# A change to a kernel

A Trainium2 kernel in raw Bass. Each change is traced through the code before it is run; then its result is given, and at the end why.

## The inputs

From the reference program:

~~~python
kernel_name = 'mk_decoder_preln_d2_seqx_r4_e06c68'
~~~

The reference program's inputs, by name, type and shape:

~~~text
x: float32 [16, 128, 256]
ctx_1024: float32 [16, 128, 256]
L0_attn_w_q: float32 [256, 1024]
L0_attn_w_k: float32 [256, 1024]
L0_attn_w_v: float32 [256, 1024]
L0_attn_w_u: float32 [1024, 256]
L0_attn_b_u: float32 [256]
L0_xattn_in_proj_w: float32 [768, 256]
L0_xattn_in_proj_b: float32 [768]
L0_xattn_out_proj_w: float32 [256, 256]
L0_xattn_out_proj_b: float32 [256]
L0_ffn_gamma: float32 [256]
L0_ffn_beta: float32 [256]
L0_ffn_w_q: float32 [2048, 256]
L0_ffn_keys: float32 [8, 64, 2, 128]
L0_ffn_key_in: float32 [4096, 256]
L0_ffn_key_out: float32 [4096, 256]
L1_attn_Wq: float32 [256, 256]
L1_attn_bq: float32 [256]
L1_attn_Wk: float32 [256, 256]
L1_attn_bk: float32 [256]
L1_attn_Wv: float32 [256, 256]
L1_attn_bv: float32 [256]
L1_attn_Wo: float32 [256, 256]
L1_attn_bo: float32 [256]
L1_attn_g: float32 [16]
L1_attn_Wg1: float32 [128, 256]
L1_attn_bg1: float32 [128]
L1_attn_Wg2: float32 [16, 128]
L1_attn_bg2: float32 [16]
L1_xattn_W: float32 [256, 256]
L1_xattn_b: float32 [256]
L1_ffn_gate_w: float32 [16, 256]
L1_ffn_expert_bias: float32 [16]
L1_ffn_w_gate: float32 [16, 256, 256]
L1_ffn_w_up: float32 [16, 256, 256]
L1_ffn_w_down: float32 [16, 256, 256]
L1_ffn_shared_gate_w: float32 [256, 256]
L1_ffn_shared_up_w: float32 [256, 256]
L1_ffn_shared_down_w: float32 [256, 256]
~~~

## The kernel

This version passes the check below. Parts that the changes do not touch are left out, as marked.

~~~python
from contextlib import ExitStack
import concourse.bass as bass
from concourse import mybir
P = 128
D = 256
KD = D // P
NB = 16
PAIRS = NB // 2
NH = 16
UNITS = 8
LN_EPS = 1e-5
NEG = -1.0e30
# ... lines 13 to 22 left out
        self.sem, self.per = sem, per
    def at(self, i, k):
        return self.per * i + k + 1
class Chain:
    def __init__(self, sem, per=None, ahead=0):
        self.sem, self.per, self.ahead, self.i, self.k = sem, per, ahead, 0, 0
# ... lines 29 to 44 left out
        sem = self.ctx.enter_context(self.nc.semaphore(f"{self.tag}_{name}"))
# ... lines 46 to 51 left out
        for sem in self.sems:
# ... lines 53 to 105 left out
    def transposed(self, pe, bank, ident, n, one=None):
# ... lines 107 to 112 left out
class HeadAttention:
    def __init__(self, s, head_dim, ident, mask, attnT, gated=False, vector_copies=()):
# ... lines 115 to 117 left out
        self.rows = 64 if head_dim == 64 else 32
# ... lines 119 to 170 left out
        before = self.probT_ready[u % 2]
# ... lines 172 to 179 left out
    def pe_weighted(self, pe, i, u, par, v_ap):
# ... lines 181 to 185 left out
        for j in range(4):
            h = 4 * g + j
            shared = self.rows == 32
            row = 64 * (h % 2) if not shared else 32 * ((h % self.tile_heads) // 2)
            col = (h // self.tile_heads) % (2 * self.chunk_units if not shared else 2)
            last = pe.matmul(self.out_bank[row:row + self.rows, col * P:(col + 1) * P], v_ap(par, b, h),
# ... lines 192 to 201 left out
    def on_pe(self, pe, i, par, scores, v_ap, before, after):
        for u in range(UNITS):
# ... lines 204 to 211 left out
            after(u)
# ... lines 213 to 234 left out
    def on_act(self, act, i, before, after):
        for u in range(UNITS):
# ... lines 237 to 243 left out
            after(u)
# ... lines 245 to 248 left out
    def on_dve(self, dve, i, par, before, after, gate=None):
        self.links.begin(i)
        for u in range(UNITS):
# ... lines 252 to 264 left out
            after(u)
# ... lines 266 to 268 left out
def stage_causal_attention(nc, x, ident, ones_row, ident_bf, mask_bf, half_mask, x_in, w_q, w_k, w_v, w_u, b_u):
# ... lines 270 to 275 left out
    with ExitStack() as ctx:
        s = Scope(nc, ctx, "a0")
        w_nat = s.sb("w_nat", [P, 3, KD, HW])
        w = [s.sb(f"w_{part}", [P, 3, KD, HW], F32R) for part in ("high", "low")]
        wu = s.sb("wu", [P, MT, D])
        bu = s.sb("bu", [P, D])
        xnT = [s.sb(f"xnT_{part}", [P, KD, 2 * P], F32R) for part in ("high", "low")]
# ... lines 283 to 318 left out
        def _(pe):
            def produce(n, r):
# ... lines 321 to 325 left out
                elif r < 10:
                    which = 0 if r < 6 else 1
                    for m in range(2):
                        t = 2 * ((r - 2) % 4) + m
                        for k in range(KD):
                            last = split_product(pe, bank[:, m * 256:(m + 1) * 256],
                                                 [part[:, which, k, t * P:(t + 1) * P] for part in w],
                                                 [part[:, k, :] for part in xnT], k == 0, k == KD - 1)
                else:
                    b, half = (r - 10) // 2, (r - 10) % 2
                    for k in range(KD):
                        last = split_product(pe, bank[:, :], [part[:, k, b * P:(b + 1) * P] for part in xnT],
                                             [part[:, 2, k, half * 512:(half + 1) * 512] for part in w],
# ... lines 339 to 362 left out
            for i, par in pairs_by_two(pe):
# ... lines 364 to 370 left out
                def after(u):
                    if u == 0 and exists(i + 1):
                        ring.wait_slot(pe, i + 1, 0)
                        ring.wait_slot(pe, i + 1, 1)
                    for r in AFTER.get(u, ()):
                        produce(i + 1, r)
                att.on_pe(pe, i, par, scores, head_values, before, after)
# ... lines 378 to 432 left out
        def _(dve):
# ... lines 434 to 454 left out
            for i, par in pairs_by_two(dve):
# ... lines 456 to 458 left out
                def after(u):
                    if u == 3:
                        ln.statistics(dve, i + 2)
                    if u == 5:
                        ln.apply(dve, i + 2)
                    if u == 7:
                        before(UNITS)
                att.on_dve(dve, i, par, before, after)
# ... lines 467 to 480 left out
        self.bank = [s.ps(f"ring{n}", [P, 512]) for n in range(2)]
# ... lines 482 to 507 left out
class Turner:
# ... lines 509 to 518 left out
    def on_pe(self, pe):
        for n, (blocks, _) in enumerate(self.jobs):
            pe.wait_ge(self.copied[n % 2], n // 2)
            at = 0
            for b in blocks:
                rows = b.shape[0]
                last = pe.transpose(self.banks[n % 2][:, at:at + rows], b, self.ident[0:rows, 0:rows])
                at += rows
# ... lines 527 to 555 left out
def token_major(pe, dst, rows, w):
    for k in range(KD):
        last = pe.matmul(dst, rows(k), w(k), start=(k == 0), stop=(k == KD - 1))
    return last
def stage_chunked_attention(nc, x, ident, ones_row, ident_bf, mask_bf, head_mask, ctx_in, w_in, b_in, w_out, b_out):
    HD = D // NH
    NQ, NK, NV, NO = 0, D, 2 * D, 3 * D
    SLOTS = 5
    AFTER = {0: (2, 3), 7: (4,), 8: (0, 1)}
    with ExitStack() as ctx:
# ... lines 566 to 623 left out
        def _(pe):
# ... lines 625 to 664 left out
            for i, par in pairs_by_two(pe):
# ... lines 666 to 673 left out
                def after(u):
                    if u == 0 and exists(i + 1):
                        ring.wait_slot(pe, i + 1, 0)
                        ring.wait_slot(pe, i + 1, 1)
                    for r in AFTER.get(u, ()):
                        produce(i + (1 if r >= 2 else 2), r)
                att.on_pe(pe, i, par, scores, head_values, before, after)
                after(UNITS)
# ... lines 682 to 710 left out
        def _(dve):
# ... lines 712 to 735 left out
            for i, par in pairs_by_two(dve):
# ... lines 737 to 740 left out
                def after(u):
                    if u == 1:
                        ln.statistics(dve, i + 2)
                    if u == 2:
                        ln.apply(dve, i + 2)
                    if u == 7:
                        before(UNITS)
                att.on_dve(dve, i, par, before, after)
# ... lines 749 to 754 left out
        self.bank = [s.ps(f"ring{n}", [P, 512]) for n in range(2)]
# ... lines 756 to 758 left out
        bank, count = self.slot[name][0], 0
# ... lines 760 to 772 left out
        bank = self.slot[name][0]
# ... lines 774 to 778 left out
        bank = self.slot[name][0]
# ... lines 780 to 784 left out
        bank = self.slot[name][0]
        eng.wait_ge(self.emptied[bank].sem, self._count(i, ahead, name) + 1)
def stage_gated_attention(nc, x, ident, head_mask, w_q, b_q, w_k, b_k, w_v, b_v, w_o, b_o, g_in, w_g1, b_g1, w_g2, b_g2):
# ... lines 788 to 792 left out
    with ExitStack() as ctx:
# ... lines 794 to 848 left out
        residual = [s.counting(f"residual{n}", 1) for n in range(2)]
# ... lines 850 to 901 left out
        def _(pe):
# ... lines 903 to 936 left out
            def scores(n, b, first=False):
                for half in range(2):
# ... lines 939 to 941 left out
                    for t in range(KD):
                        for m in range(2):
                            rows = slice(64 * half + 32 * m, 64 * half + 32 * m + 32)
                            last = pe.matmul(score[half][:, m, t * 2 * P:(t + 1) * 2 * P], kT[rows, b, t, :],
                                             qM[rows, b, t, :, :].rearrange("p a q -> p (a q)"), start=True, stop=True,
                                             skip_group_check=True)
                    last.then_inc(scored.sem, 1)
            def weigh(i, b, par):
                pe.wait_ge(exp_ready.sem, exp_ready.at(i, 2 * b + 2))
                pe.wait_ge(residual[b].sem, residual[b].at(i, 0))
# ... lines 952 to 1051 left out
        def _(dve):
# ... lines 1053 to 1098 left out
            def add_residual(i, b):
# ... lines 1100 to 1102 left out
                dve.tensor_tensor(tile, out[b][:, 0:D], tile, ALU.add).then_inc(residual[b].sem, 1)
# ... lines 1104 to 1333 left out
def stage_product_keys(nc, x, ident, gamma, beta, w_q, keys, key_in, key_out):
    H, NK, TOP = 8, 64, 8
    KW = P
    R = NK // 2
# ... lines 1338 to 1340 left out
    HALF = P // 2
    W_SCALE = 4096.0
    GT = 16
    GU = HALF // GT
    with ExitStack() as ctx:
        s = Scope(nc, ctx, "f")
        hT = s.sb("hT", [P, KD, TOKENS])
        kiT = [s.sb(f"kiT_{part}", [P, KD, SPLIT, P], F32R) for part in ("high", "low")]
        kiT_rest = s.sb("kiT_rest", [P, KD, R - SPLIT, P])
        ko = s.sb("ko", [P, R, D])
        gel = s.sb("gel", [P, R, 2 * P])
# ... lines 1352 to 1354 left out
        with ExitStack() as prep_ctx:
# ... lines 1356 to 1368 left out
            for k in range(KD):
                for r in range(0, R, 4):
                    blocks = [gel[:, r + j, k * P:(k + 1) * P] for j in range(4)]
                    if r < SPLIT:
                        turner.jobs.append((blocks, [part[:, k, r:r + 4, :].rearrange("p r c -> p (r c)") for part in kiT]))
# ... lines 1374 to 1391 left out
            def _(sp):
# ... lines 1393 to 1397 left out
                for b in range(2):
                    sp.dma_start(gel[b * NK:(b + 1) * NK, :, :],
                                 key_in.rearrange("(i r b) d -> b i r d", r=R, b=2)[b]).then_inc(in_loaded, 16)
                for b in range(2):
                    sp.dma_start(ko[b * NK:(b + 1) * NK, :, :],
                                 key_out.rearrange("(i r b) d -> b i r d", r=R, b=2)[b]).then_inc(kept, 16)
# ... lines 1404 to 1478 left out
        hT_pair = [s.sb(f"hT_pair_{part}", [P, KD, 2 * P], F32R) for part in ("high", "low")]
# ... lines 1480 to 1495 left out
        code_twice = s.sb("code_twice", [P, 2, HALF, 2], F16)
        w_twice = s.sb("w_twice", [P, 2, HALF, 2], F16)
        row_hot = s.sb("row_hot", [P, HALF, P], F16)
        col_hot = s.sb("col_hot", [P, 2, HALF, R], F16)
        sim_bank = [s.ps(f"sim{n}", [P, 512]) for n in range(2)]
        act_bank = [s.ps(f"act{n}", [P, 512]) for n in range(2)]
        g_bank = [s.ps(f"g{n}", [P, 512]) for n in range(2)]
        out_bank = s.ps("out", [P, 2, D])
        turn_bank = s.ps("turn", [P, 512])
        iota_made = s.sem("iota_made")
        iota_ready = s.sem("iota_ready")
        xb_ready = s.sem("xb_ready")
        sims_ready = s.sem("sims_ready")
        sims_used = s.counting("sims_used", 1)
        weight_in = s.sem("weight_in")
        weight_exp = s.sem("weight_exp")
        codes_ready = s.sem("codes_ready")
        codes_turned = s.counting("codes_turned", 1)
        codes_copied = s.counting("codes_copied", 1)
        hot_ready = s.sem("hot_ready")
        col_ready = s.counting("col_ready", 1)
        g_ready = [s.counting(f"g_ready{q}", GU) for q in range(2)]
        h_high = s.sem("h_high")
        h_low = s.sem("h_low")
        g_used = [s.counting(f"g_used{q}", GU) for q in range(2)]
        act_ready = [s.sem(f"act_ready{q}") for q in range(2)]
        act_used = [s.counting(f"act_used{q}", R // 4) for q in range(2)]
        out_ready = s.counting("out_ready", 2)
        out_used = [s.counting(f"out_used{t}", 1) for t in range(2)]
        PICK_LINKS, HOT_LINKS = 11, 3
        first_links = Chain(s.sem("first_links"))
        links = Chain(s.sem("links"), 2 * (PICK_LINKS + HOT_LINKS))
        block = s.block()
        @block.gpsimd
        def _(pool):
            pool.iota(ints[:, :], pattern=[[1, P]], base=0, channel_multiplier=0).then_inc(iota_made, 1)
        def weight_bank(m, q):
            return (g_bank if m % 2 == 0 else act_bank)[q]
        def batch_norm(act, n):
            if not exists(n):
                return
            for k in range(KD):
                last = act.activation(xbT[:, k, :], hT[:, k, bass.ds(n * 2 * P, 2 * P)], ACT.Identity,
                                      bias=bn_shift[:, k:k + 1], scale=bn_scale[:, k:k + 1])
            last.then_inc(xb_ready, 1)
            act.copy(hT_pair[0][:, :, :], hT[:, :, bass.ds(n * 2 * P, 2 * P)]).then_inc(h_high, 1)
        @block.tensor
        def _(pe):
            def similarities(i, t, step):
                if not exists(i):
                    return
                n = 2 * i + t
                ax, k = step // 2, step % 2
                if step == 0:
                    pe.wait_ge(xb_ready, i + 1)
                    pe.wait_ge(sims_used.sem, sims_used.at(n, 0))
                last = pe.matmul(sim_bank[ax][:, :], xbT[:, k, t * P:(t + 1) * P],
                                 fused[:, k, ax * 512:(ax + 1) * 512], start=(k == 0), stop=(k == KD - 1))
                if step == 3:
                    last.then_inc(sims_ready, 1)
            def turn_codes(i, t):
                if not exists(i):
                    return
                n = 2 * i + t
                pe.wait_ge(codes_ready, n + 1)
                pe.wait_ge(codes_copied.sem, codes_copied.at(n, 0))
                for m in range(3):
                    last = pe.transpose(turn_bank[:, m * P:(m + 1) * P],
                                        codes[:, m, :, :].rearrange("p a n -> p (a n)"), ident[:, :])
                last.then_inc(codes_turned.sem, 1)
            for step in range(4):
                similarities(0, 0, step)
            pe.wait_ge(kept, 32)
            for i in pairs_but_last(pe):
                def activations(u):
                    q = u % 2
                    pe.wait_ge(act_used[q].sem, act_used[q].at(i, u // 2))
                    for j in range(2):
                        for k in range(KD):
                            dst, r = act_bank[q][:, j * 2 * P:(j + 1) * 2 * P], 2 * u + j
                            if r < SPLIT:
                                last = split_product(pe, dst, [part[:, k, r, :] for part in kiT],
                                                     [part[:, k, :] for part in hT_pair], k == 0, k == KD - 1)
                            else:
# ... lines 1580 to 1615 stand in the diff
                    if u == 1:
# ... lines 1617 to 1627 stand in the diff
                if not exists(i):
                    return
                n = 2 * i + t
                act.wait_ge(weight_in, n + 1)
                act.activation(weight[:, :, :], weight[:, :, :], ACT.Exp).then_inc(weight_exp, 1)
            batch_norm(act, 0)
            exponentials(0, 0)
            for i in pairs_but_last(act):
                act.wait_ge(out_ready.sem, out_ready.at(i, 0))
                for u in range(16):
                    q = u % 2
                    act.wait_ge(act_ready[q], 8 * i + u // 2 + 1)
                    act.activation(gel[:, 2 * u:2 * u + 2, :].rearrange("p r t -> p (r t)"), act_bank[q][:, :],
                                   ACT.Gelu).then_inc(act_used[q].sem, 1)
                    if u == 13:
                        exponentials(i, 1)
                act.wait_ge(sims_ready, 2 * i + 2)
                batch_norm(act, i + 1)
                exponentials(i + 1, 0)
        @block.vector
        def _(dve):
            def choose(chain, i, t):
                if not exists(i):
                    return
                n = 2 * i + t
                dve.wait_ge(sims_ready, n + 1)
                dve.memset(spare[:, :], 0.0)
                for ax in range(2):
                    for h in range(H):
                        last = dve.max(best[:, ax, h, :], sim_bank[ax][:, h * NK:(h + 1) * NK])
                chain.link(dve, last)
                dve.memset(spare[:, :], 0.0)
                for ax in range(2):
                    for h in range(H):
                        last = dve.max_index(best_key[:, ax, h, :], best[:, ax, h, :],
                                             sim_bank[ax][:, h * NK:(h + 1) * NK])
                last.then_inc(sims_used.sem, 1)
                chain.link(dve, dve.tensor_tensor(
                    sums[:, :, :, :], best[:, 0, :, :].unsqueeze(3).broadcast_to([P, H, TOP, TOP]),
                    best[:, 1, :, :].unsqueeze(2).broadcast_to([P, H, TOP, TOP]), ALU.add))
                dve.memset(spare[:, :], 0.0)
                for h in range(H):
                    last = dve.max(pick[:, h, :], sums[:, h, :, :].rearrange("p a b -> p (a b)"))
                chain.link(dve, last)
                dve.tensor_tensor(weight[:, :, :], pick[:, :, :], pick[:, :, 0:1].broadcast_to([P, H, TOP]),
                                  ALU.subtract).then_inc(weight_in, 1)
                for h in range(H):
                    last = dve.max_index(pick_at[:, h, :], pick[:, h, :], sums[:, h, :, :].rearrange("p a b -> p (a b)"))
                chain.link(dve, last)
                dve.tensor_single_scalar(rank[:, 0, :], pick_at[:, :, :].rearrange("p h k -> p (h k)"), 3,
                                         ALU.logical_shift_right)
                chain.link(dve, dve.tensor_single_scalar(rank[:, 1, :], pick_at[:, :, :].rearrange("p h k -> p (h k)"), 7,
                                                         ALU.bitwise_and))
                chain.link(dve, dve.tensor_tensor(
                    match[:, :, :, :].rearrange("p a n k -> p (a n) k"),
                    rank[:, :, :].rearrange("p a n -> p (a n)").unsqueeze(2).broadcast_to([P, 2 * PICKS, TOP]),
                    iota[:, 0:TOP].unsqueeze(1).broadcast_to([P, 2 * PICKS, TOP]), ALU.is_equal))
                mv4 = match[:, :, :, :].rearrange("p a (h n) k -> p (a h) n k", h=H)
                chain.link(dve, dve.tensor_tensor(
                    mv4, mv4, best_key[:, :, :, :].rearrange("p a h k -> p (a h) k").unsqueeze(2)
                    .broadcast_to([P, 2 * H, TOP, TOP]), ALU.mult))
                with nc.allow_low_precision(reason="one key below 64 and seven zeros: exact"):
                    chain.link(dve, dve.tensor_reduce(index[:, :, :].rearrange("p a n -> p (a n)"),
                                                      match[:, :, :, :].rearrange("p a n k -> p (a n) k"), AX.X, ALU.add))
                dve.tensor_scalar(high[:, 0, :], index[:, 1, :], 1, 6, ALU.bitwise_and, ALU.logical_shift_left)
                chain.link(dve, dve.tensor_single_scalar(high[:, 1, :], index[:, 1, :], 1, ALU.logical_shift_right))
                dve.wait_ge(codes_turned.sem, codes_turned.at(n, 0))
                for d in range(2):
                    dve.tensor_tensor(codes[:, 0, d, :], high[:, 0, :], index[:, 0, :], ALU.add)
                    dve.tensor_copy(codes[:, 1, d, :], high[:, 1, :])
                dve.wait_ge(weight_exp, n + 1)
                chain.link(dve, dve.tensor_reduce(weight_sum[:, :], weight[:, :, :], AX.X, ALU.add))
                chain.link(dve, dve.reciprocal(weight_sum[:, :], weight_sum[:, :]))
                for d in range(2):
                    last = dve.scalar_tensor_tensor(
                        codes[:, 2, d, :].rearrange("p (h k) -> p h k", h=H), weight[:, :, :], W_SCALE,
                        weight_sum[:, :].unsqueeze(2).broadcast_to([P, H, TOP]), ALU.mult, ALU.mult)
                last.then_inc(codes_ready, 1)
            def one_hot(chain, i, t):
                if not exists(i):
                    return
                n = 2 * i + t
                dve.wait_ge(codes_turned.sem, codes_turned.at(n, 1))
                dve.wait_ge(g_ready[1].sem, g_ready[1].at(n, 0))
                turned = turn_bank[:, 0:3 * P].rearrange("p (m a t) -> p m a t", m=3, a=2)
                halves = [slice(q * HALF, (q + 1) * HALF) for q in range(2)]
                for q, rows in enumerate(halves):
                    dve.tensor_copy(code_twice[rows, :, :, :],
                                    turned[rows, 0:2, q, :].unsqueeze(3).broadcast_to([HALF, 2, HALF, 2]))
                    last = dve.tensor_copy(w_twice[rows, 0, :, :],
                                           turned[rows, 2, q, :].unsqueeze(2).broadcast_to([HALF, HALF, 2]))
                chain.link(dve, last)
                for q, rows in enumerate(halves):
                    last = dve.tensor_tensor(w_twice[rows, 1, :, :],
                                             turned[rows, 2, q, :].unsqueeze(2).broadcast_to([HALF, HALF, 2]),
                                             w_twice[rows, 0, :, :], ALU.subtract)
                last.then_inc(codes_copied.sem, 1)
                def by_twos(hot):
                    return hot.rearrange("p t (c d) -> p t c d", d=2)
                def per_token(twice, width):
                    return twice.unsqueeze(2).broadcast_to([P, HALF, width // 2, 2])
                def numbers(width):
                    return iota_half[:, 0:width].rearrange("p (c d) -> p c d", d=2).unsqueeze(1) \
                        .broadcast_to([P, HALF, width // 2, 2])
                chain.link(dve, dve.tensor_tensor(by_twos(col_hot[:, 1, :, :]), per_token(code_twice[:, 1, :, :], R), numbers(R),
                                                  ALU.is_equal))
                dve.wait_ge(codes_copied.sem, codes_copied.at(n, 1))
                chain.link(dve, dve.tensor_tensor(by_twos(col_hot[:, 0, :, :]), by_twos(col_hot[:, 1, :, :]),
                                                  per_token(w_twice[:, 0, :, :], R), ALU.mult))
                last = dve.tensor_tensor(by_twos(col_hot[:, 1, :, :]), by_twos(col_hot[:, 1, :, :]),
                                         per_token(w_twice[:, 1, :, :], R), ALU.mult)
# ... lines 1739 to 1745 stand in the diff
                for m in range(GU):
                    for q in range(2):
                        t0 = t * P + q * HALF + GT * m
                        g = gel[:, :, t0:t0 + GT]
# ... lines 1750 to 1755 stand in the diff
                dve.tensor_tensor(xb, out_bank[:, t, :], xb, ALU.add).then_inc(out_used[t].sem, 1)
            dve.wait_ge(iota_made, 1)
            dve.tensor_copy(iota_half[:, :], ints[:, :]).then_inc(iota_ready, 1)
            dve.tensor_copy(iota[:, :], ints[:, :]).then_inc(iota_ready, 1)
            dve.wait_ge(iota_ready, 2)
            def split_pair(i):
                if exists(i):
                    dve.wait_ge(h_high, i + 1)
                    dve.tensor_tensor(hT_pair[1][:, :, :], hT[:, :, bass.ds(i * 2 * P, 2 * P)], hT_pair[0][:, :, :],
                                      ALU.subtract).then_inc(h_low, 1)
            split_pair(0)
            choose(first_links, 0, 0)
            for i in pairs_but_last(dve):
                links.begin(i)
                one_hot(links, i, 0)
                choose(links, i, 1)
# ... lines 1772 to 1779 stand in the diff
                    links.end()
def stage_experts(nc, x, ident, ones_row, gate_w, gate_b, w_gate, w_up, w_down, s_gate, s_up, s_down):
    NE = 16
    TOP = 8
    ROUTE_SCALE = 2.826
    HID = 256
    TOKENS = NB * P
    GROUP = 512
    GROUPS = TOKENS // GROUP
    TAKEN = -3.0e38
    with ExitStack() as ctx:
        s = Scope(nc, ctx, "m")
        gw = s.sb("gw", [NE, D])
        gwT = s.sb("gwT", [P, KD, NE])
        gb_row = s.sb("gb_row", [1, NE])
        gate_bias = s.sb("gate_bias", [P, NE])
        xnT_pair = [s.sb(f"xnT_pair{n}", [P, KD, 2 * P]) for n in range(2)]
        xnT = [s.sb(f"xnT_{part}", [P, KD, TOKENS], F32R) for part in ("high", "low")]
        score = s.sb("score", [P, NB, NE])
        chosen_by = s.sb("chosen_by", [P, NB, NE])
        top = s.sb("top", [P, NB, TOP])
        left = s.sb("left", [P, NB, NE])
        total = s.sb("total", [P, NB])
        combine = s.sb("combine", [P, NB, NE + 1])
        w_nat = s.sb("w_nat", [P, 6, D])
        wT = [[s.sb(f"wT{n}_{part}", [P, 3, KD, HID], F32R) for part in ("high", "low")] for n in range(2)]
        silu = s.sb("silu", [P, 2, GROUP])
        act_up = s.sb("act_up", [P, 2, GROUP])
        hidden = [s.sb(f"hidden_{part}", [P, 2, 2, GROUP], F32R) for part in ("high", "low")]
        ln = LayerNorm(s, x)
        gate_bank = [s.ps(f"gate{n}", [P, GROUP]) for n in range(2)]
        up_bank = [s.ps(f"up{n}", [P, GROUP]) for n in range(2)]
        y_bank = [s.ps(f"y{n}", [P, 2 * D]) for n in range(2)]
        turn_bank = s.ps("turn", [P, 512])
        first_turn_banks = (turn_bank, *y_bank)
        route_bank = s.ps("route", [P, 512])
        loaded = s.sem("loaded")
        gate_T = s.sem("gate_T")
        gate_T_copied = s.sem("gate_T_copied")
        ones_set = s.sem("ones_set")
        pair_turned = s.counting("pair_turned", 1)
        pair_copied = s.counting("pair_copied", 1)
        pair_high = s.counting("pair_high", 1)
        pair_low = s.counting("pair_low", 1)
        logits_ready = s.counting("logits_ready", 1)
        logits_exp = s.sem("logits_exp")
        w_loaded = s.sem("w_loaded")
        w_turned = s.counting("w_turned", 3)
        w_high = s.counting("w_high", 3)
        w_low = s.counting("w_low", 3)
        gate_ready = [s.counting(f"gate_ready{n}", GROUPS) for n in range(2)]
        up_ready = [s.counting(f"up_ready{n}", GROUPS) for n in range(2)]
        silu_ready = [s.counting(f"silu_ready{n}", GROUPS) for n in range(2)]
        product_ready = [s.counting(f"product_ready{n}", GROUPS) for n in range(2)]
        high_ready = [s.counting(f"high_ready{n}", GROUPS) for n in range(2)]
        low_ready = [s.counting(f"low_ready{n}", GROUPS) for n in range(2)]
        y_ready = [s.counting(f"y_ready{n}", GROUPS) for n in range(2)]
        y_added = [s.counting(f"y_added{n}", GROUPS) for n in range(2)]
        route_links = Chain(s.sem("route_links"))
        block = s.block()
        def wait(eng, signal, i, k):
            eng.wait_ge(signal.sem, signal.at(i, k))
        @block.sync
        def _(sp):
            sp.dma_start(gw[:, :], gate_w).then_inc(loaded, 16)
            sp.dma_start(gb_row[:, :], gate_b.rearrange("(a d) -> a d", a=1)).then_inc(loaded, 16)
            def load(parts):
                for m, w in enumerate(parts):
                    sp.dma_start(w_nat[:, 2 * m:2 * m + 2, :], w.rearrange("(t p) n -> p t n", p=P)).then_inc(w_loaded, 16)
            load((s_gate, s_up, s_down))
            with sp.Fori(1, NE + 1) as e:
                wait(sp, w_turned, e, 0)
                load([w[bass.ds(e - 1, 1), :, :].rearrange("a o n -> (a o) n") for w in (w_gate, w_up, w_down)])
            sp.wait_ge(w_loaded, 48 * (NE + 1))
        @block.gpsimd
        def _(pool):
            ln.setup(pool)
            pool.memset(combine[:, :, 0:1], 1.0).then_inc(ones_set, 1)
            with pool.Fori(0, PAIRS) as n:
                ln.root(pool, n)
# ... lines 1860 to 1866 left out
        def turn_weights(pe, e, m, bank=turn_bank):
# ... lines 1868 to 1875 left out
        def expert_on_pe(pe, e, par, last_one=False):
            wait(pe, w_low, e, 3)
            def projection(bank, which, g, m):
                for k in range(KD):
                    last = split_product(pe, bank[:, :], [w[:, which, k, m * P:(m + 1) * P] for w in wT[par]],
                                         [part[:, k, g * GROUP:(g + 1) * GROUP] for part in xnT], k == 0, k == KD - 1)
# ... lines 1882 to 1887 left out
            def down(g):
                for m in range(2):
                    wait(pe, low_ready[m], e, g + 1)
                for n in range(2):
                    wait(pe, y_added[n], e, g)
                    for t in range(2):
                        for k in range(2):
                            at = (2 * n + t) * P
                            last = split_product(pe, y_bank[n][:, t * D:(t + 1) * D],
                                                 [part[:, g % 2, k, at:at + P] for part in hidden],
# ... lines 1898 to 1973 left out
        def _(dve):
# ... lines 1975 to 1983 left out
            def low_part(i):
                wait(dve, pair_high, i, 1)
                high, low = (part[:, :, i * 2 * P:(i + 1) * 2 * P] for part in xnT)
# ... lines 1987 to 2146 left out
~~~

## The check

Each version is built for the chip and then run in the instruction-level simulator with its race detector on. The run must end, and the outputs must be finite and agree with the reference within bounds. A version can fail by a data race, a semaphore race, a deadlock, NaN or inf, wrong values, a read of memory that it has not written, or a refusal by the build. The simulator fills memory that was never written with NaN and refuses most reads of bytes that still belong to an earlier tile. The race detector takes semaphore waits and drains, with what follows from them, as order. Queue order serves between TensorE's matmuls and transposes, except in the row-tile case below; on another engine it does not order a compute instruction's write after an earlier compute instruction's read, whatever the distance. It also counts as data races, when nothing orders them, two engines on one PSUM bank and 32-partition quadrant, reads included; two matmuls from different row tiles of one tiling mode into one bank and quadrant; and two Pool instructions in which different Q7 cores both read or both write the same 16 partitions, the cores being counted from each operand's start partition. A wait on an engine's compute instruction covers its earlier compute instructions. Most reads of SBUF or PSUM bytes last written under another tensor's name are refused, padding included.

## Change 1, to the kernel above

~~~diff
--- before.py
+++ after.py
@@ -1580,36 +1580,42 @@
                                 last = pe.matmul(dst, kiT_rest[:, k, r - SPLIT, :], hT[:, k, bass.ds(i * 2 * P, 2 * P)],
                                                  start=(k == 0), stop=(k == KD - 1))
                     last.then_inc(act_ready[q], 1)
-                def weights(t):
+                def start_weights(t):
                     n = 2 * i + t
                     pe.wait_ge(hot_ready, n + 1)
                     pe.wait_ge(col_ready.sem, col_ready.at(n, 1))
                     for q in range(2):
                         pe.wait_ge(act_used[q].sem, act_used[q].at(i, R // 4))
-                    for m in range(GU):
-                        for q in range(2):
-                            if m >= 2:
-                                pe.wait_ge(g_used[q].sem, g_used[q].at(n, m - 1))
-                        for j in range(GT):
-                            for part in range(2):
-                                for q in range(2):
-                                    rows = slice(q * HALF, (q + 1) * HALF)
-                                    last = pe.matmul(weight_bank(m, q)[:, j * R:(j + 1) * R], row_hot[rows, GT * m + j, :],
-                                                     col_hot[rows, part, GT * m + j, :],
-                                                     start=(part == 0), stop=(part == 1))
-                                    if j == GT - 1 and part == 1:
-                                        last.then_inc(g_ready[q].sem, 1)
-                        if t == 0:
-                            similarities(i + 1, 0, m)
-                def outputs(t):
+                def weight_group(t, m):
+                    n = 2 * i + t
+                    for q in range(2):
+                        if m >= 2:
+                            pe.wait_ge(g_used[q].sem, g_used[q].at(n, m - 1))
+                    for j in range(GT):
+                        for part in range(2):
+                            for q in range(2):
+                                rows = slice(q * HALF, (q + 1) * HALF)
+                                last = pe.matmul(weight_bank(m, q)[:, j * R:(j + 1) * R], row_hot[rows, GT * m + j, :],
+                                                 col_hot[rows, part, GT * m + j, :],
+                                                 start=(part == 0), stop=(part == 1))
+                                if j == GT - 1 and part == 1:
+                                    last.then_inc(g_ready[q].sem, 1)
+                def outputs(t, between):
                     n = 2 * i + t
                     for q in range(2):
                         pe.wait_ge(g_used[q].sem, g_used[q].at(n, GU))
                     pe.wait_ge(out_used[t].sem, out_used[t].at(i, 0))
                     for r in range(R):
+                        between(r)
                         last = pe.matmul(out_bank[:, t, :], gel[:, r, t * P:(t + 1) * P], ko[:, r, :],
                                          start=(r == 0), stop=(r == R - 1))
                     last.then_inc(out_ready.sem, 1)
+                def second_weights(r):
+                    if r == 24:
+                        start_weights(1)
+                        weight_group(1, 0)
+                    if r == 28:
+                        weight_group(1, 1)
                 pe.wait_ge(h_low, i + 1)
                 for u in range(16):
                     activations(u)
@@ -1617,11 +1623,16 @@
                         turn_codes(i, 0)
                     if 4 <= u < 8:
                         similarities(i, 1, u - 4)
-                weights(0)
+                start_weights(0)
+                for m in range(GU):
+                    weight_group(0, m)
+                    similarities(i + 1, 0, m)
                 turn_codes(i, 1)
-                outputs(0)
-                weights(1)
-                outputs(1)
+                outputs(0, second_weights)
+                weight_group(1, 2)
+                weight_group(1, 3)
+                pe.wait_ge(out_used[0].sem, out_used[0].at(i, 1))
+                outputs(1, lambda r: None)
         @block.scalar
         def _(act):
             def exponentials(i, t):
@@ -1739,7 +1750,7 @@
                 last.then_inc(col_ready.sem, 1)
                 dve.tensor_tensor(by_twos(row_hot[:, :, :]), per_token(code_twice[:, 0, :, :], P), numbers(P),
                                   ALU.is_equal).then_inc(hot_ready, 1)
-            def apply_weights(i, t):
+            def apply_weights(i, t, after=lambda m: None):
                 n = 2 * i + t
                 for q in range(2):
                     dve.wait_ge(act_used[q].sem, act_used[q].at(i, R // 4))
@@ -1750,6 +1761,7 @@
                         dve.wait_ge(g_ready[q].sem, g_ready[q].at(n, m + 1))
                         dve.scalar_tensor_tensor(g, weight_bank(m, q)[:, :].rearrange("p (t r) -> p r t", r=R), 1.0 / W_SCALE, g,
                                                  ALU.mult, ALU.mult).then_inc(g_used[q].sem, 1)
+                    after(m)
             def residual(i, t):
                 dve.wait_ge(out_ready.sem, out_ready.at(i, t + 1))
                 xb = x[:, bass.ds(2 * i + t, 1), :].rearrange("p a d -> p (a d)")
@@ -1772,8 +1784,7 @@
                 apply_weights(i, 0)
                 one_hot(links, i, 1)
                 split_pair(i + 1)
-                residual(i, 0)
-                apply_weights(i, 1)
+                apply_weights(i, 1, lambda m: residual(i, 0) if m == 1 else None)
                 choose(links, i + 1, 0)
                 residual(i, 1)
                 if exists(i + 1):
~~~

### Trace

1. The diff, hunk by hunk.
- Hunk 1, TensorE: `weights(t)` splits into `start_weights` (waits on `hot_ready`, `col_ready`, `act_used`) and `weight_group(t, m)` (waits on `g_used`, writes `g_bank`/`act_bank`, increments `g_ready`). `outputs` gains `between(r)`; `second_weights` issues groups (1,0) at r = 24 and (1,1) at r = 28.
- Hunk 2, TensorE order: weights of t = 0, `turn_codes(i, 1)`, `outputs(0)` with two weight groups inside, groups (1,2) and (1,3), a new wait `out_used[0].at(i, 1)`, then `outputs(1)`.
- Hunks 3 and 4: `apply_weights` gains the hook `after(m)`.
- Hunk 5, VectorE: `residual(i, 0)`, which reads `out_bank`, moves to after m = 1 of `apply_weights(i, 1)`.

2. Counts. R = 32, HALF = 64, GT = 16, GU = 4, `at(i, k) = per*i + k + 1`. The body of `counting` is left out. The passing wait `sims_used.at(0, 0)` = 1 comes before any increment, so these semaphores hold a preset of 1 and `at(i, k)` means per*i + k real increments. So `out_used[0].at(i, 1)` means i + 1 residuals for t = 0, that is `residual(i, 0)` done. The number of increments per pair is unchanged on every semaphore: 8 on each `g_ready[q]` and `g_used[q]`, 2 on `out_ready`, 1 on each `out_used`.

3. TensorE work for t = 0. `start_weights(0)` followed by `weight_group(0, m)` and `similarities(i + 1, 0, m)` is the old `weights(0)` instruction for instruction. No wait has been dropped in the split.

4. Banks of the early groups. `weight_bank(0, q)` is `g_bank[q]` and `weight_bank(1, q)` is `act_bank[q]`. Could group (1,0) overwrite a bank that VectorE still reads for t = 0? `outputs(0)` opens with `g_used[q].at(n, GU)`: for i = 0 that is 4 real increments, all four reads of t = 0; for i = 3 (n = 6) it is 28. That wait precedes r = 0, so it precedes r = 24 and r = 28. ScalarE's reads of `act_bank` are closed by `act_used[q].at(i, R // 4)` in `start_weights`. Groups m = 2 and 3 keep `g_used[q].at(n, m - 1)`: for n = 1 that is 5 and 6 real increments, the reads of m = 0 and m = 1 of t = 1.

5. Accumulation bits. The `out_bank[:, 0, :]` group is open (r = 0 to 31) while other `start=True` matmuls run. The Trainium skill, page "PSUM — Partial Sum Buffer", states that a first matmul clears bits only in the 2 KiB bank that holds its output. `out_bank` is [P, 2, 256] fp32, 2048 bytes, a full bank, and each `g_bank` and `act_bank` is [P, 512], a full bank of its own. The eight tensors fill the eight banks. The partial sum keeps its bits, and r = 24 onward still adds.

6. Row tiles. Rows 0 to 63 write `weight_bank(m, 0)` and rows 64 to 127 write `weight_bank(m, 1)`, so two row tiles never meet in one bank. The 128-row output matmuls beside them write `out_bank` only.

7. Deadlock, pair 0, TensorE against VectorE.
- TensorE `turn_codes(0, 1)` needs `codes_ready` 2, given by `choose(links, 0, 1)` earlier in the VectorE stream.
- TensorE r = 24 waits for `hot_ready` ≥ 2 and `col_ready.at(1, 1)`, both from `one_hot(links, 0, 1)`. That function waits on `codes_turned.at(1, 1)` and `g_ready[1].at(1, 0)` (4 real), both issued before `outputs(0)`. Neither needs `out_ready`.
- `split_pair(1)` waits on `h_high` 2. ScalarE reaches `batch_norm(act, 1)` after its 16 Gelu steps and `sims_ready` ≥ 2, all supplied earlier in the TensorE stream.
- `apply_weights(0, 1)` m = 0 and 1 need groups (1,0) and (1,1), now issued inside `outputs(0)`.
- `residual(0, 0)` waits `out_ready.at(0, 1)`; r = 29 to 31 have no wait, so it arrives.
- Groups (1,2) and (1,3) need only the m = 0 and m = 1 reads, which precede the residual on VectorE. VectorE m = 2 and 3 then proceed.
- The new wait is met by `residual(0, 0)`, and `outputs(1)` needs `g_used.at(1, 4)`, 8 real. No cycle forms. Later pairs shift each count by its period; on the last pair `split_pair`, `similarities` and `choose` return on `exists`.

8. `gel` shared between engines. VectorE `apply_weights(i, 1)` can now rewrite `gel` while TensorE still runs r = 25 to 31 of `outputs(0)`. Do they overlap? TensorE reads `gel[:, r, 0:128]`; VectorE touches columns `t0 = 128 + 64q + 16m` to `t0 + 16`, within 128 to 255. The bytes are disjoint and SBUF carries no bank rule in the check. ScalarE's next write of `gel` waits on `out_ready.at(i + 1, 0)`, which is 2i + 2 real increments, the end of `outputs(1)`.

9. `out_bank` as one bank. `residual(i, 0)` reads columns 0 to 255 and `outputs(1)` writes 256 to 511 of the same bank, a conflict if unordered. The new `pe.wait_ge(out_used[0].sem, out_used[0].at(i, 1))` orders the read before the write; `g_used.at(n, GU)` comes from later VectorE instructions and covers it too. The read itself follows `outputs(0)` through `out_ready.at(i, 1)`. In the other direction, `residual(i, 1)` precedes `apply_weights(i + 1, 0)` on VectorE, whose `g_used` increments gate the next `outputs(0)`.

10. `row_hot` and `col_hot`. `one_hot(i, 1)` rewrites them after `g_ready[1].at(n, 0)`, the last matmul of group (0,3). `one_hot(i + 1, 0)` waits for 4(2i + 2) real increments, the last matmul of group (1,3), which is q = 1, part = 1, j = 15 and covers the earlier TensorE reads.

11. Next pair's activations into `act_bank`. The last VectorE read of `act_bank` is m = 3 of t = 1, and `outputs(1)` waits for it before TensorE reaches `activations`.

12. VectorE neighbours of the moved residual. It reads and writes `x` block 2i and reads one PSUM operand. Its neighbours touch `gel` and a weight bank, so no byte is shared. It carries no `chain.link`, so the `links` count stays at 28 per pair.

13. Semaphore races. Besides its preset, each touched semaphore has one incrementing engine, so a value names one increment. The order of `g_ready[q]` increments is still (0,0) to (0,3), then (1,0) to (1,3); only their place relative to `out_ready` moved. `out_used[0]` is now waited at two values per pair, i + 1 and i + 2; the next increment past i + 2 needs `out_ready` from the next pair, which TensorE issues after the wait.

14. Weighing. No fault was found: counts are unchanged, the waits form no cycle, and the arithmetic is the same. The riskiest new accesses are the weight groups written to `g_bank` and `act_bank` inside the open output group, closed by `g_used[q].at(n, GU)` at the head of `outputs(0)`, and the moved read of `out_bank`, closed by the `out_used[0].at(i, 1)` wait. The forecast is a pass.

Verdict before the run: it passes the check (chance of passing: 90 in 100).

### Result

The version passed the check. It also gave the right result on a Trainium2 chip.

## Why change 1 passed

A near version failed with a data race:

~~~text
PsumBankConflict: PSUM bank conflict (core 0): PE WRITE(f_out) and the earlier DVE READ(f_out) both use PSUM bank 6, partitions 0-31, and nothing orders them: the earlier instruction is DVE instruction #1070 and engine PE is only synchronized with DVE instructions through #1069.
Prior Instruction I-6920 : DVE TensorTensor out=[dt.float32@g_x_set:R[DVE_tmp_6925][[4608, 128], [1, 256]]] in=[dt.float32@f_out_set:[[512, 128], [1, 256]], dt.float32@g_x_set:R[DVE_tmp_6925][[4608, 128], [1, 256]]] op=AluOpType.add  update:S[f_out_used0]++1
[cut]
~~~

From that version to this one:

~~~diff
--- before.py
+++ after.py
@@ -1632,4 +1632,5 @@
                 weight_group(1, 2)
                 weight_group(1, 3)
+                pe.wait_ge(out_used[0].sem, out_used[0].at(i, 1))
                 outputs(1, lambda r: None)
         @block.scalar
@@ -1750,5 +1751,5 @@
                 dve.tensor_tensor(by_twos(row_hot[:, :, :]), per_token(code_twice[:, 0, :, :], P), numbers(P),
                                   ALU.is_equal).then_inc(hot_ready, 1)
-            def apply_weights(i, t):
+            def apply_weights(i, t, after=lambda m: None):
                 n = 2 * i + t
                 for q in range(2):
@@ -1761,4 +1762,5 @@
                         dve.scalar_tensor_tensor(g, weight_bank(m, q)[:, :].rearrange("p (t r) -> p r t", r=R), 1.0 / W_SCALE, g,
                                                  ALU.mult, ALU.mult).then_inc(g_used[q].sem, 1)
+                    after(m)
             def residual(i, t):
                 dve.wait_ge(out_ready.sem, out_ready.at(i, t + 1))
@@ -1783,6 +1785,5 @@
                 one_hot(links, i, 1)
                 split_pair(i + 1)
-                apply_weights(i, 1)
-                residual(i, 0)
+                apply_weights(i, 1, lambda m: residual(i, 0) if m == 1 else None)
                 choose(links, i + 1, 0)
                 residual(i, 1)
~~~

The weak place is `out_bank`: `[P, 2, D]` fp32 is 2 × 256 × 4 = 2048 bytes, one bank. `residual(i, 0)` reads columns 0 to 255 and `outputs(1)` writes 256 to 511. The Trainium skill, page "PSUM — Partial Sum Buffer", states that two engines on one bank and quadrant collide even at disjoint columns, with an error status and mostly wrong reads. The message applies the same rule.

Before the change, `residual(i, 0)` stood ahead of `apply_weights(i, 1)`, so the wait on `g_used[q].at(n, GU)` in `outputs(1)` covered it.

The near version put the residual after `apply_weights(i, 1)`. Its message names I-6920, the VectorE read of `f_out` that increments `f_out_used0`, as #1070, with TensorE synchronized only through #1069, likely the last `g_used` instruction. The message is cut before the write; by the code it belongs to `outputs(1)`, since `outputs(0)` of this pair precedes the read through `out_ready` and `outputs(0)` of the next pair waits on `out_used[0]`. The wait `out_used[1].at(i, 0)` there covers only the previous pair's residual.

This version closes the gap twice. `after(m)` issues the residual at `m == 1`, ahead of the four VectorE instructions of m = 2 and 3, so `g_used[q].at(n, GU)` covers it again. `pe.wait_ge(out_used[0].sem, out_used[0].at(i, 1))` waits on the read itself. By the code either should suffice; no run of either alone is shown.

The trace in hindsight. Step 9 decided it: it treated `out_bank` as one bank and named both lines that order the residual's read before `outputs(1)`; step 14 credited the explicit wait alone. Step 8 is false in "still runs r = 25 to 31": `between(r)` precedes the matmul, so group (1,0) increments `g_ready` before r = 24 and the overlap is r = 24 to 31. The columns remain disjoint. Step 2 inferred a preset of 1 from the left-out `counting`, and the later counts of real increments rested on it; the run ending without deadlock agrees with that. Step 5 assumed fp32 for `out_bank`, which the message confirms. Step 7's last-pair remark rested on the left-out `exists` and `pairs_but_last`. Step 7 also listed only TensorE supplies on ScalarE's way to `batch_norm(act, 1)` and missed `exponentials(0, 1)` at `u == 13`, which waits on `weight_in` from VectorE; `choose(links, 0, 1)` gives it ahead of `split_pair(1)`, so no cycle forms.

To carry over. When a VectorE read of a PSUM tensor moves later in its stream, check whether the wait ahead of the next TensorE write to that bank, other columns included, still names that read or a later VectorE compute instruction.
